# A change to a kernel

A Trainium2 kernel in raw Bass. Each change is traced through the code before it is run; then its result is given, and at the end why.

## The inputs

From the reference program:

~~~python
kernel_name = 'mk_vit_tower_d1_tok_img768_r4_48a25b'
~~~

The reference program's inputs, by name, type and shape:

~~~text
x: float32 [64, 3, 96, 96]
L0_tok_conv_w: float32 [192, 3, 16, 16]
L0_tok_conv_b: float32 [192]
L0_tok_pos_table: float32 [1024, 192]
L0_attn_Wq: float32 [192, 192]
L0_attn_Wk: float32 [192, 192]
L0_attn_bk: float32 [192]
L0_attn_Wv: float32 [192, 192]
L0_attn_bv: float32 [192]
L0_attn_gq: float32 [192]
L0_attn_gk: float32 [192]
L0_attn_Wo: float32 [192, 192]
L0_attn_bo: float32 [192]
L0_ffn_Ws: float32 [192, 9]
L0_ffn_bs: float32 [9]
L0_ffn_W1: float32 [9, 192, 768]
L0_ffn_b1: float32 [9, 768]
L0_ffn_W2: float32 [9, 768, 192]
L0_ffn_b2: float32 [9, 192]
~~~

## The kernel

This version passes the check below. Parts that the changes do not touch are left out, as marked.

~~~python
from contextlib import ExitStack
import concourse.bass as bass
from concourse import mybir
F32 = mybir.dt.float32
I32 = mybir.dt.int32
ALU = mybir.AluOpType
ACT = mybir.ActivationFunctionType
AX = mybir.AxisListType
P = 128
IMAGES, CHANNELS, SIDE = 64, 3, 96
PATCH = 16
GRID = SIDE // PATCH
SEQ = GRID * GRID
TOKENS = IMAGES * SEQ
TILES = TOKENS // P
D = 192
DB = D - P
# ... lines 18 to 27 stand in the diff
EXPERTS = 9
EPS = 1e-5
GROUPS = (TOKENS + (EXPERTS - 1) * (P - 1)) // P
AHEAD = 10
EARLY_ROWS = 4
ROW = D + 2
STEP_IMAGES = 2
ROW_PARTS = ((0, 2), (2, 8), (8, TILES))
STEPS = IMAGES // STEP_IMAGES
BASES_FIRST = 12
PAIR_STEPS = STEPS // 2
SPREAD_LAG, SCORE_LAG, WEIGH_LAG = 6, 7, 8
MIXER_START = TILES + 2
PATCH_END = WEIGH_LAG + PAIR_STEPS
STEP_TOKENS = STEP_IMAGES * SEQ
K3 = TRIPLE * SEQ
TE = TILES * EXPERTS
POS_TABLE_SIDE = 32
# ... lines 46 to 59 stand in the diff
    with ExitStack() as ctx:
        def sb(name, cols, dt=F32):
            return ctx.enter_context(nc.sbuf_tensor(name, [P, cols], dt))
        def sem(name):
            return ctx.enter_context(nc.semaphore(name))
        bank = [ctx.enter_context(nc.psum_tensor(f"bank{i}", [P, 512], F32)) for i in range(4)]
        score_banks = [ctx.enter_context(nc.psum_tensor(f"score_banks{i}", [P, 2 * 512], F32)) for i in range(2)]
        bank += [score_banks[i // 2][:, i % 2 * 512:i % 2 * 512 + 512] for i in range(4)]
        W1A = sb("W1A", EXPERTS * DFF)
        W1B = sb("W1B", EXPERTS * DFF)
        W2 = sb("W2", EXPERTS * FC * D)
        B2 = sb("B2", EXPERTS * D)
# ... lines 72 to 74 left out
        WO = sb("WO", 2 * D)
        WR = sb("WR", 2 * EXPERTS)
        NEGHALF = sb("NEGHALF", 2)
        LOG = sb("LOG", TE)
# ... lines 79 to 81 left out
        IDS = sb("IDS", TILES, I32)
        SLOT_ROWS = sb("SLOT_ROWS", 2 * GROUPS)
        ID = [sb(f"ID{i}", 1, I32) for i in range(2)]
        GROUP_EXPERT = sb("GROUP_EXPERT", GROUPS, I32)
        def const(name, rows=P):
            a, b = CONSTS[name]
            return CST[0:rows, a:b]
# ... lines 89 to 95 left out
        PT = [cut(KC * P) for _ in range(2)]
        CW = cut(KC * D)
        WQKV = [cut(3 * D) for _ in range(2)]
        XN = [cut(D) for _ in range(2)]
        QKN = [cut(4 * P) for _ in range(2)]
        VST = [cut(D) for _ in range(2)]
        marks[0] = 0
        HT = [cut(DFF) for _ in range(2)]
# ... lines 104 to 111 left out
        RT = cut(8 * TE)
        RINGS = sb("RINGS", 3600)
        def ring(at, n):
            return [RINGS[:, at + i * n:at + (i + 1) * n] for i in range(2)]
        nk, ns = 2 * STEP_IMAGES * K3, STEP_IMAGES * TRIPLES * SEQ
        KR = ring(0, nk)
# ... lines 118 to 121 left out
        XT = [sb(f"XT{i}", 2 * P) for i in range(2)]
        V2 = [sb(f"V2{i}", STEP_IMAGES * D) for i in range(2)]
        VS = [sb(f"VS{i}", STEP_IMAGES * TRIPLES * DB) for i in range(2)]
        NP2 = STEP_IMAGES * TRIPLES
        MX = sb("MX", NP2)
        SM = sb("SM", NP2)
# ... lines 128 to 133 stand in the diff
        MVH = [sb(f"MVH{i}", 2) for i in range(2)]
        MVQK = [sb(f"MVQK{i}", 4) for i in range(2)]
        RSH = [sb(f"RSH{i}", 1) for i in range(2)]
        RSQK = [sb(f"RSQK{i}", 2) for i in range(2)]
        VE = sb("VE", 3)
        CB = sb("CB", D)
        SMALL = sb("SMALL", 16 * TILES)
        SMALLE = sb("SMALLE", 8 * EXPERTS)
        GCMP = sb("GCMP", GROUPS * EXPERTS)
# ... lines 143 to 154 left out
        gains_in = sem("gains_in")
        conv_w_in = sem("conv_w_in")
        qkv_w_in = sem("qkv_w_in")
        mixer_w_in = sem("mixer_w_in")
        expert_w_in = sem("expert_w_in")
        patch_in = [sem(f"patch_in{i}") for i in range(2)]
# ... lines 161 to 166 stand in the diff
        h_stats = sem("h_stats")
        h_aggr = sem("h_aggr")
        h_rstd = sem("h_rstd")
        xn_ready = sem("xn_ready")
        h_plus_xn = sem("h_plus_xn")
# ... lines 172 to 191 left out
        denom = sem("denom")
# ... lines 193 to 239 left out
        def two_by_two(e, step, lags, tiles, after=None, counts=None, start=0, outside=0):
            counts = counts or [tiles] * len(lags)
            last = max(lags)
            end = max(lag + count for lag, count in zip(lags, counts))
            first = max(last + 2, outside)
# ... lines 245 to 255 left out
        def one_by_one(step, lags, tiles, after=None, counts=None, start=0):
# ... lines 257 to 263 left out
        def _(sp):
            def h_rows(t0, t1):
                return slice(t0 * D, t1 * D)
            def load_rows(part):
                t0, t1 = ROW_PARTS[part]
                sp.dma_start(H[:, h_rows(t0, t1)], pos[:, h_rows(t0, t1)]).then_inc(pos_in[part], 16)
            sp.dma_start(PT[0], patches[0]).then_inc(patch_in[0], 16)
            sp.dma_start(CW, conv_w).then_inc(conv_w_in, 16)
            sp.dma_start(CB[:], conv_b).then_inc(pos_in[0], 16)
# ... lines 273 to 280 stand in the diff
                sp.dma_start(PT[par], patches[bass.ds(t, 1)].rearrange("a p n -> (a p) n")).then_inc(patch_in[par], 16)
            def store_v(t, par):
                sp.wait_ge(v_copied, t + 1)
                sp.dma_start(v_dram[bass.ds(t * P, P)], VST[par]).then_inc(v_stored[par], 16)
            def load_up(e):
                cols = bass.ds(e * DFF, DFF)
                sp.dma_start(W1A[:, cols], w1[:, cols]).then_inc(expert_w_in, 16)
                sp.dma_start(W1B[0:DB + 1, cols], w1_rest[:, cols]).then_inc(expert_w_in, 16)
            def load_down(e):
                cols = bass.ds(e * FC * D, FC * D)
                sp.dma_start(W2[:, cols], w2[:, cols]).then_inc(expert_w_in, 16)
            def v2_load(p, i, k):
                sp.wait_ge(v_stored[0], 16 * (i + (k + 2) // 2 + 1))
                sp.wait_ge(v_stored[1], 16 * (i + (k + 1) // 2 + 1))
                for par in range(2):
                    a = 2 * p + par
                    if k >= 1:
                        sp.wait_ge(vs_ready, a - 1)
                    for copy in range(TRIPLE):
                        sp.dma_start(V2[par][copy * SEQ:copy * SEQ + SEQ, :].rearrange("p (n d) -> p n d", n=STEP_IMAGES),
                                     v_by_image[:, bass.ds(a * STEP_IMAGES, STEP_IMAGES), :]).then_inc(v2_in[par], 16)
            def load_step(i, ks):
# ... lines 303 to 311 stand in the diff
                    t, par, half = tile_at(i, kp)
                    load_patch(t, par)
                if kv is not None:
                    t, par, half = tile_at(i, kv)
                    store_v(t, par)
# ... lines 317 to 321 left out
            two_by_two(sp, load_step, (0, 4, SPREAD_LAG + 2, TILES - EXPERTS), TILES,
                       counts=(TILES, TILES, PAIR_STEPS, EXPERTS))
            sp.dma_start(B2[:], b2).then_inc(expert_w_in, 16)
            def store_base(t):
                sp.wait_ge(base_ready, t + 1)
                sp.dma_start(out[t * P:t * P + P], BASE[t % 4]).then_inc(out_stored[t % 4], 16)
            for t in range(BASES_FIRST):
                store_base(t)
            sp.wait_ge(scattered, 16 * TILES)
            for r in range(2):
                sp.dma_start(XF[r], packed[r * P:r * P + P]).then_inc(xr_in[r], 16)
            sp.dma_start(SLOT_ROWS[:, :].rearrange("p (g w) -> p g w", w=2),
# ... lines 334 to 336 left out
            def load_group(i, ks):
                n, par, half = tile_at(i, ks[0])
                sp.wait_ge(ffn_t_done, n - 1)
                sp.dma_start(XF[par], packed[bass.ds(n * P, P)]).then_inc(xr_in[par], 16)
            two_by_two(sp, load_group, (0,), GROUPS, start=2)
            for ring4 in range(4):
                sp.wait_ge(out_stored[ring4], 16 * len(range(ring4, TILES, 4)))
            for par in range(2):
                sp.wait_ge(y_added[par], 16 * len(range(par, GROUPS, 2)))
        @block.tensor
        def _(pe):
            ident = const("ident")
            def conv(i, k):
# ... lines 350 to 353 left out
                for c in range(KC):
                    last = pe.matmul(bank[0][:, 0:D], PT[par][:, c * P:c * P + P], CW[:, c * D:c * D + D],
                                     start=c == 0, stop=c == KC - 1)
                last.then_inc(conv_done, 1)
            def transpose_tile(src, dst):
                pe.transpose(dst[:, 0:P], src[:, 0:P], ident)
                return pe.transpose(dst[0:DB, P:2 * P], src[:, P:D], ident)
# ... lines 361 to 365 left out
                if k >= 3:
                    pe.wait_ge(qkT_copied, t - 2)
                transpose_tile(XN[par], bank[1]).then_inc(xt_transposed, 1)
            weighed, projected = [0], [0]
            def project(i, k):
# ... lines 371 to 377 stand in the diff
                x = XT[par]
                pe.matmul(bank[2][:, 0:2 * D], x[:, 0:P], WQKV[0][:, 0:2 * D], start=True, stop=False)
                pe.matmul(bank[2][:, 0:2 * D], x[0:DB + 1, P:2 * P], WQKV[1][0:DB + 1, 0:2 * D], start=False, stop=True).then_inc(qk_done, 1)
                if k >= 1:
                    pe.wait_ge(v_copied, t)
                if weighed[0]:
                    pe.wait_ge(o_copied, weighed[0])
                pe.matmul(bank[3][:, 0:D], x[:, 0:P], WQKV[0][:, 2 * D:3 * D], start=True, stop=False)
                pe.matmul(bank[3][:, 0:D], x[0:DB + 1, P:2 * P], WQKV[1][0:DB + 1, 2 * D:3 * D], start=False, stop=True).then_inc(v_done, 1)
                projected[0] = t + 1
            def transpose_qk(i, k):
# ... lines 389 to 391 left out
                for j in range(4):
                    last = pe.transpose(bank[1][:, j * P:j * P + P], QKN[par][:, j * P:j * P + P], ident)
                last.then_inc(qkT_done, 1)
            def scores(p, par, k):
# ... lines 396 to 399 left out
                for c in range(2):
                    for n in range(STEP_IMAGES):
                        m, to = c * STEP_IMAGES + n, (n * 2 + c) * SEQ
                        for b in range(2):
                            rows = slice(b * DB, b * DB + TW)
                            queries = QK[rows, c * TOKENS + a * STEP_TOKENS + n * SEQ:c * TOKENS + a * STEP_TOKENS + (n + 1) * SEQ]
                            last = pe.matmul(score_banks[par][0:K3, b * 512 + to:b * 512 + to + SEQ],
                                             KR[par][rows, m * K3:(m + 1) * K3], queries, start=True, stop=True)
                last.then_inc(scores_done, 1)
            def weigh_v(p, par):
                a = 2 * p + par
                pe.wait_ge(vs_ready, a + 1)
                pe.wait_ge(v_copied, projected[0])
                if a >= 1:
                    pe.wait_ge(o_copied, a)
                weighed[0] = a + 1
                for c in range(2):
                    for n in range(STEP_IMAGES):
                        for b in range(2):
                            at = (n * TRIPLES + 2 * c + b) * DB
                            m = b * 2 * STEP_IMAGES + n * 2 + c
                            col = D + c * STEP_TOKENS + n * SEQ
                            last = pe.matmul(bank[3][b * DB:b * DB + DB, col:col + SEQ], VS[par][0:K3, at:at + DB],
                                             PR[par][0:K3, m * SEQ:(m + 1) * SEQ], start=True, stop=True)
                last.then_inc(pv_done, 1)
            def patch_step(i, ks):
                kc, kq, kp, kx, k_scores, k_weigh = ks
# ... lines 427 to 430 left out
                if k_weigh is not None:
                    weigh_v(tile_at(i, k_weigh)[0], 0)
                if kq is not None:
                    transpose_qk(i, kq)
                if k_scores is not None:
# ... lines 436 to 450 stand in the diff
                    pe.wait_ge(h2_added, t)
                o = OR[par]
                pe.matmul(bank[0][:, 0:D], o[0:OROWS, 0:P], WO[0:OROWS, 0:D], start=True, stop=False)
                pe.matmul(bank[0][:, 0:D], o[0:OROWS + 1, P:2 * P], WO[0:OROWS + 1, D:2 * D], start=False, stop=True).then_inc(w_done, 1)
            def ffn_up(n, x, first, rest, guard):
                for c in range(FC):
# ... lines 457 to 460 left out
                    last = pe.matmul(bank[3 + g][:, at:at + P], rest[0:DB + 1, c * P:c * P + P], x[0:DB + 1, P:2 * P],
                                     start=False, stop=True)
                    if c % (FC // 2) == FC // 2 - 1:
                        last.then_inc(f1_done, 1)
            def ffn_down(n, par, expert, guard):
                if guard:
                    pe.wait_ge(y_used, n - 1)
                for c in range(FC):
                    if c % (FC // 2) == 0:
                        pe.wait_ge(gelu_done, 2 * n + 1 + c // (FC // 2))
                    last = pe.matmul(bank[6 + par][:, 0:D], HT[par][:, c * P:c * P + P], W2[:, bass.ds((expert * FC + c) * D, D)],
                                     start=c == 0, stop=c == FC - 1)
                last.then_inc(y_done, 1)
            def route(t, par, guard):
# ... lines 475 to 479 left out
                pe.matmul(bank[2][:, 0:EXPERTS], x[:, 0:P], WR[:, 0:EXPERTS], start=True, stop=False)
                pe.matmul(bank[2][:, 0:EXPERTS], x[0:DB + 1, P:2 * P], WR[0:DB + 1, EXPERTS:2 * EXPERTS],
# ... lines 482 to 488 left out
            def mixer_step(i, ks):
                kw, k1, kr, kf, kh = ks
                if kf is not None:
                    t, par, half = tile_at(i, kf)
                    if kf == 0:
                        pe.wait_ge(v_copied, TILES)
                        pe.wait_ge(expert_w_in, 16 * (3 * EXPERTS + 1))
# ... lines 496 to 519 left out
            def count_ranks(s):
                if s == TILES + 1:
                    pe.wait_ge(chosen, 1)
                    onehot = RT[:, 0:TE]
                    pe.wait_ge(h2_added, TILES)
                    pe.matmul(bank[0][:, 0:TE], const("before"), onehot, start=True, stop=True)
                    pe.matmul(bank[2][:, 0:TE], const("ones"), onehot, start=True, stop=True).then_inc(ranks_done, 1)
            mixer_lags = (0, 1, 2, AHEAD, AHEAD + 1)
            def mixer_beside(s):
                if s >= MIXER_START:
                    mixer_step(0, stages(s - MIXER_START, mixer_lags, [TILES] * 5))
                if s == PATCH_END - 1:
                    weigh_v(PAIR_STEPS - 1, 1)
            pe.sem_inc(qkT_done, 2)
            pe.wait_ge(conv_w_in, 16)
            one_by_one(patch_step, (0, 4, 2, 1, SCORE_LAG, WEIGH_LAG), TILES,
                       counts=(TILES,) * 4 + (PAIR_STEPS,) * 2, after=mixer_beside)
            two_by_two(pe, mixer_step, mixer_lags, TILES, count_ranks, start=PATCH_END - MIXER_START)
            def group_step(i, ks):
# ... lines 539 to 546 left out
                if kh is not None:
                    n, par, half = tile_at(i, kh)
                    expert = pe.value_load(GROUP_EXPERT[0:1, bass.ds(n, 1)], min_val=0, max_val=EXPERTS - 1)
                    ffn_down(TILES + n, par, expert, True)
            pe.wait_ge(groups_ready, 1)
            pe.wait_ge(set_up, 6)
            two_by_two(pe, group_step, (0, 1, 2), GROUPS)
        @block.scalar
        def _(act):
            def copy_xt(dst, src):
                act.activation(dst[:, 0:P], src[:, 0:P], ACT.Copy)
                return act.activation(dst[0:DB, P:2 * P], src[0:DB, P:2 * P], ACT.Copy)
            def exp_scores(p, par, k):
                a = 2 * p + par
                act.wait_ge(s_shifted, a + 1)
                if k >= 1:
                    act.wait_ge(pv_done, a - 1)
                act.activation(PR[par][0:K3, :], SB[par][0:K3, :], ACT.Exp, scale=HD ** -0.5).then_inc(exp_done, 1)
            def copy_o(p, par):
                a = 2 * p + par
                act.wait_ge(pv_done, a + 1)
                o = QK[0:OROWS, 0:2 * TOKENS].rearrange("p (c n) -> p c n", c=2)
                act.activation(o[:, :, bass.ds(a * STEP_TOKENS, STEP_TOKENS)],
                               bank[3][0:OROWS, D:D + 2 * STEP_TOKENS].rearrange("p (c n) -> p c n", c=2),
                               ACT.Copy).then_inc(o_copied, 1)
            def patch_step(i, ks):
                kx, kv, kq, k_exp, k_o = ks
                if k_exp is not None:
                    exp_scores(tile_at(i, k_exp)[0], 0, k_exp)
                if k_o is not None:
                    copy_o(tile_at(i, k_o)[0], 0)
                if kq is not None:
                    t, par, half = tile_at(i, kq)
                    act.wait_ge(qkT_done, t + 3)
# ... lines 581 to 594 stand in the diff
                    t, par, half = tile_at(i, kx)
                    act.wait_ge(xt_transposed, t + 1)
                    if kx >= 2:
                        act.wait_ge(v_done, t - 1)
                    copy_xt(XT[par], bank[1]).then_inc(xt_copied, 1)
            def gelu(n, par, guard):
# ... lines 601 to 605 left out
            def mixer_step(i, ks):
                ko, kx, kg = ks
                if kg is not None:
                    t, par, half = tile_at(i, kg)
                    gelu(t, par, kg >= 2)
                if ko is not None:
# ... lines 612 to 618 stand in the diff
                    if ko >= 2:
                        act.wait_ge(w_done, t - 1)
                    o = QK[0:OROWS, 0:2 * TOKENS].rearrange("p (c n) -> p c n", c=2)
                    act.activation(OR[par][0:OROWS, :].rearrange("p (c n) -> p c n", c=2), o[:, :, bass.ds(t * P, P)],
                                   ACT.Copy).then_inc(or_ready, 1)
                if kx is not None:
# ... lines 625 to 630 left out
            def exp_logits(s):
                if s == TILES + 2:
                    act.wait_ge(log_shifted, 1)
                    act.activation(RT[:, 3 * TE:4 * TE], RT[:, 2 * TE:3 * TE], ACT.Exp).then_inc(log_exp, 1)
# ... lines 635 to 638 left out
            two_by_two(act, patch_step, (1, 2, 4, SCORE_LAG, WEIGH_LAG), TILES,
                       counts=(TILES,) * 3 + (PAIR_STEPS,) * 2, after=mixer_beside)
# ... lines 641 to 655 left out
            two_by_two(act, group_step, (0, 1), GROUPS)
        @block.vector
        def _(dve):
            def norm(dst, src, mv, rstd):
                return dve.tensor_scalar(dst, src, mv[:, 0:1], rstd, ALU.subtract, ALU.mult)
            for par in range(2):
# ... lines 662 to 668 stand in the diff
                    p = tile_at(i, k_share)[0]
                    a = 2 * p + d
                    dve.wait_ge(exp_done, a + 1)
                    dve.reduce_sum(SM[0:K3, :], PR[d][0:K3, :].rearrange("p (m q) -> p m q", q=SEQ), axis=AX.X).then_inc(denom, 1)
                if k_max is not None:
                    b = 2 * tile_at(i, k_max)[0] + m
                    dve.wait_ge(scores_done, b + 1)
                    scored = score_banks[m][0:K3, :].rearrange("p (b n) -> p b n", b=2)[:, :, 0:ns // 2]
                    scored = scored.rearrange("p b (m q) -> p b m q", q=SEQ)
                    top = MX[0:K3, :].rearrange("p (b m) -> p b m", b=2)
                    dve.reduce_max(top, scored, axis=AX.X).then_inc(max_ready, 1)
                if k_share is not None:
                    dve.wait_ge(denom, 3 * a + 1)
                    dve.reciprocal(RC[0:K3, :], SM[0:K3, :]).then_inc(denom, 1)
                if k_max is not None:
                    dve.wait_ge(max_ready, b + 1)
                    dve.tensor_tensor(SB[m][0:K3, :].rearrange("p (b m q) -> p b m q", b=2, q=SEQ), scored,
                                      top.unsqueeze(3).to_broadcast([K3, 2, NP2 // 2, SEQ]), ALU.subtract).then_inc(s_shifted, 1)
                if k_share is not None:
# ... lines 688 to 697 stand in the diff
                    t, par, half = tile_at(i, kn)
                    dve.wait_ge(h_rstd, t + 1)
                    if kn >= 2:
                        dve.wait_ge(xt_transposed, t - 1)
                        dve.wait_ge(h_plus_xn, t - 1)
                    norm(XN[par], H[:, bass.ds(t * D, D)], MVH[par], RSH[par][:, 0:1]).then_inc(xn_ready, 1)
                if kq is not None:
                    t, par, half = tile_at(i, kq)
                    dve.wait_ge(qk_rstd, t + 1)
                    dve.wait_ge(qkT_done, t + 1)
                    for j in range(2):
                        padded = QKN[par][:, 2 * j * P:2 * (j + 1) * P].rearrange("p (t w) -> p t w", t=TRIPLES)[:, :, 0:TW]
                        last = norm(padded, bank[2][:, j * D:j * D + D].rearrange("p (t w) -> p t w", t=TRIPLES),
                                    MVQK[par][:, 2 * j:2 * j + 2], RSQK[par][:, j:j + 1])
# ... lines 712 to 720 stand in the diff
                if kh is not None:
                    t, par, half = tile_at(i, kh)
                    if kh in (2, 4, 6, 8):
                        dve.wait_ge(h_set, t // 2 + 1)
                    elif kh == 10:
# ... lines 726 to 728 left out
                    dve.tensor_tensor(h, bank[0][:, 0:D], h, ALU.add).then_inc(h_added, 1)
# ... lines 730 to 736 left out
                if ks_ is not None:
                    t, par, half = tile_at(i, ks_)
                    dve.wait_ge(qk_done, t + 1)
                    for j in range(2):
                        last = dve.bn_stats(STQK[:, 6 * j:6 * j + 6], bank[2][:, j * D:j * D + D])
                    last.then_inc(qk_stats, 1)
                    dve.wait_ge(qk_stats, t + 1)
                    ride(dve)
                    for j in range(2):
                        last = dve.bn_aggr(MVQK[par][:, 2 * j:2 * j + 2], STQK[:, 6 * j:6 * j + 6])
                    last.then_inc(qk_aggr, 1)
            def mixer_step(i, ks):
                kw, kl, kh = ks
                if kw == PATCH_END - MIXER_START:
                    dve.wait_ge(o_copied, STEPS)
                    for par in range(2):
                        dve.memset(XTF[par][DB:DB + 1, P:2 * P], 1.0).then_inc(set_up, 1)
                if kw is not None:
# ... lines 755 to 757 left out
                    dve.tensor_copy(XN2T[DB:DB + 1, bass.ds(t * 2 * P + P, P)], const("ones")[DB:DB + 1])
                    dve.wait_ge(w_done, t + 1)
                    h = H[:, bass.ds(t * D, D)]
                    dve.tensor_tensor(h, bank[0][:, 0:D], h, ALU.add).then_inc(h2_added, 1)
# ... lines 762 to 767 left out
                if kl is not None:
                    t, par, half = tile_at(i, kl)
                    dve.wait_ge(router_done, t + 1)
                    dve.tensor_copy(LOG[:, bass.ds(t * EXPERTS, EXPERTS)], bank[2][:, 0:EXPERTS]).then_inc(log_copied, 1)
# ... lines 772 to 784 left out
                if kh is not None:
                    t, par, half = tile_at(i, kh)
                    dve.wait_ge(y_done, t + 1)
                    dve.tensor_tensor(COMMON[:, :, bass.ds(t * (D // 2), D // 2)],
                                      bank[6 + par][:, 0:D].rearrange("p (g n) -> p g n", g=2),
                                      B2[:, 0:D].rearrange("p (g n) -> p g n", g=2), ALU.add).then_inc(y_used, 1)
# ... lines 791 to 795 left out
            def te(n):
                return RT[:, n * TE:n * TE + TE]
            def by_tile(ap):
                return ap.rearrange("p (t e) -> p t e", e=EXPERTS)
            def by_expert(ap):
                return ap.rearrange("p (e t) -> p e t", t=TILES)
            def over_e(ap):
                return ap.unsqueeze(2).to_broadcast([P, TILES, EXPERTS])
            def over_t(ap):
                return ap.unsqueeze(1).to_broadcast([P, TILES, EXPERTS])
            def small(n):
                return SMALL[:, n * TILES:n * TILES + TILES]
            def per_e(n):
                return SMALLE[:, n * EXPERTS:n * EXPERTS + EXPERTS]
            onehot, scratch, shifted, exped = te(0), te(1), te(2), te(3)
            top, total, prob, inverse, is0, keep, pick = (small(n) for n in range(7))
            counts, running, before = te(4), te(5), te(6)
            def choose():
                dve.wait_ge(log_copied, TILES)
                then(dve.reduce_max(top, by_tile(LOG[:, :]), axis=AX.X))
                dve.tensor_tensor(by_tile(shifted), by_tile(LOG[:, :]), over_e(top), ALU.subtract).then_inc(log_shifted, 1)
                then(dve.tensor_tensor(by_tile(scratch), by_tile(LOG[:, :]), over_e(top), ALU.is_equal))
                then(dve.tensor_tensor(by_tile(scratch), by_tile(scratch), over_t(const("first")), ALU.mult))
                then(dve.reduce_max(pick, by_tile(scratch), axis=AX.X))
                dve.tensor_tensor(by_tile(onehot), over_t(const("first")), over_e(pick), ALU.is_equal).then_inc(chosen, 1)
            def shares():
                dve.wait_ge(log_exp, 1)
                then(dve.reduce_sum(total, by_tile(exped), axis=AX.X))
# ... lines 824 to 826 left out
                then(dve.tensor_tensor(inverse, prob, inverse, ALU.mult))
                then(dve.tensor_scalar(keep, prob, -1.0, 1.0, ALU.mult, ALU.add))
                then(dve.tensor_tensor(inverse, inverse, keep, ALU.subtract))
                then(dve.tensor_tensor(inverse, inverse, is0, ALU.mult))
                then(dve.tensor_tensor(KEEP1[:, :], keep, inverse, ALU.add))
                then(dve.tensor_tensor(inverse, prob, is0, ALU.mult))
                then(dve.tensor_tensor(SHARE[:, :], prob, inverse, ALU.subtract))
                dve.wait_ge(xn2_saved, TILES)
                for place, t0, t1 in ((XN2_EARLY, 0, EARLY_ROWS), (XN2_LATE, EARLY_ROWS, TILES)):
                    rows = place.rearrange("p (t w) -> p t w", w=ROW)
                    dve.tensor_copy(rows[:, :, D], SHARE[:, t0:t1])
                    last = dve.tensor_copy(rows[:, :, D + 1].bitcast(I32), IDS[:, t0:t1])
                last.then_inc(rows_tagged, 1)
            def slots():
                dve.wait_ge(ranks_done, 1)
                then(dve.tensor_copy(by_expert(counts), bank[2][:, 0:TE].rearrange("p (t e) -> p e t", e=EXPERTS)))
                then(dve.tensor_tensor_scan(running, const("keep"), counts, 0.0, ALU.mult, ALU.add))
                then(dve.tensor_tensor(before, running, counts, ALU.subtract))
                then(dve.tensor_tensor(by_expert(scratch), by_expert(running)[:, :, TILES - 1].unsqueeze(2).to_broadcast([P, EXPERTS, TILES]),
                                       const("thresholds").unsqueeze(1).to_broadcast([P, EXPERTS, TILES]), ALU.is_gt))
                then(dve.reduce_sum(per_e(0), by_expert(scratch), axis=AX.X))
                then(dve.memset(per_e(0)[:, 0:1], 0.0))
                then(dve.tensor_tensor_scan(per_e(1), const("ones")[:, 0:EXPERTS], per_e(0), 0.0, ALU.mult, ALU.add))
                then(dve.tensor_tensor(per_e(2), per_e(1), per_e(0), ALU.subtract))
                then(dve.tensor_scalar(per_e(3), per_e(2), float(P), None, ALU.mult))
                then(dve.tensor_tensor(by_expert(before), by_expert(before), per_e(3).unsqueeze(2).to_broadcast([P, EXPERTS, TILES]), ALU.add))
                then(dve.tensor_tensor(by_tile(scratch), bank[0][:, 0:TE].rearrange("p (t e) -> p t e", e=EXPERTS),
                                       before.rearrange("p (e t) -> p t e", t=TILES), ALU.add))
                then(dve.tensor_tensor(scratch, scratch, onehot, ALU.mult))
                then(dve.reduce_sum(top, by_tile(scratch), axis=AX.X))
                then(dve.tensor_scalar(pick, by_tile(onehot)[:, :, 0], float(GROUPS * P), None, ALU.mult))
                then(dve.tensor_tensor(top, top, pick, ALU.add))
                dve.tensor_copy(SLOT[:, :], top).then_inc(slots_ready, 1)
            def group_experts():
                cmp = GCMP[0:1, :].rearrange("p (g e) -> p g e", e=EXPERTS)
                then(dve.tensor_tensor(cmp, per_e(1)[0:1, :].unsqueeze(1).to_broadcast([1, GROUPS, EXPERTS]),
                                       const("groups", 1).unsqueeze(2).to_broadcast([1, GROUPS, EXPERTS]), ALU.is_le))
                then(dve.reduce_sum(SMALL[0:1, 8 * TILES:8 * TILES + GROUPS], cmp, axis=AX.X))
                dve.tensor_scalar(GROUP_EXPERT[0:1, :], SMALL[0:1, 8 * TILES:8 * TILES + GROUPS], float(EXPERTS - 1), None,
                                  ALU.min).then_inc(groups_ready, 1)
            def copy_w1(n, par, guard):
                expert = dve.value_load(GROUP_EXPERT[0:1, bass.ds(n, 1)], min_val=0, max_val=EXPERTS - 1)
# ... lines 869 to 872 left out
                dve.tensor_copy(W1R[par][0:DB + 1, DFF:2 * DFF], W1B[0:DB + 1, cols]).then_inc(w1_copied, 1)
            def base(t):
                if t >= 4:
                    dve.wait_ge(out_stored[t % 4], 16 * (t // 4))
                dve.scalar_tensor_tensor(out=BASE[t % 4].rearrange("p (g n) -> p g n", g=2),
                                         in0=COMMON[:, :, t * (D // 2):(t + 1) * (D // 2)], scalar=KEEP1[:, t:t + 1],
                                         in1=H[:, t * D:t * D + D].rearrange("p (g n) -> p g n", g=2),
                                         op0=ALU.mult, op1=ALU.add).then_inc(base_ready, 1)
# ... lines 881 to 893 left out
            def mixer_beside(s):
                if s == MIXER_START - 1:
                    dve.wait_ge(v_done, TILES)
                    for par in range(2):
                        dve.memset(OR[par][P - 32:P, P:2 * P], 1.0).then_inc(set_up, 1)
                    dve.wait_ge(h_plus_xn, TILES)
                if s >= MIXER_START:
# ... lines 901 to 907 stand in the diff
                if kw is not None:
                    n, par, half = tile_at(i, kw)
                    copy_w1(n, par, True)
                if kh is not None:
                    n, par, half = tile_at(i, kh)
                    expert = dve.value_load(GROUP_EXPERT[0:1, bass.ds(n, 1)], min_val=0, max_val=EXPERTS - 1)
# ... lines 914 to 916 left out
                    dve.tensor_tensor(YR[par], bank[6 + par][:, 0:D], B2[:, bass.ds(expert * D, D)], ALU.add).then_inc(y_used, 1)
# ... lines 918 to 920 left out
                    dve.tensor_scalar(YR[par], YR[par], SLOT_ROWS[:, bass.ds(n * 2, 1)], None, ALU.mult).then_inc(y_scaled, 1)
            two_by_two(dve, group_step, (0, 2), GROUPS, start=2)
        @block.gpsimd
        def _(pool):
            pool.memset(NEGHALF[:, :], -0.5).then_inc(zeroed, 1)
            def add_bias(t0, t1):
                h = H[:, t0 * D:t1 * D].rearrange("p (t d) -> p t d", d=D)
                pool.tensor_tensor(h, h, CB[:, :].unsqueeze(1).to_broadcast([P, t1 - t0, D]), ALU.add).then_inc(h_set, 1)
            pool.wait_ge(pos_in[0], 32)
            add_bias(0, 2)
            def spread(p, par, k):
# ... lines 932 to 934 left out
                for c in range(2):
                    keys = QK[:, bass.ds((2 + c) * TOKENS + a * STEP_TOKENS, STEP_TOKENS)].rearrange("p (n k) -> p n k", k=SEQ)
                    shape = [P, STEP_IMAGES, TRIPLE, SEQ]
                    last = pool.tensor_tensor(KR[par][:, c * nk // 2:(c + 1) * nk // 2].rearrange("p (n h k) -> p n h k", h=TRIPLE, k=SEQ),
                                              keys.unsqueeze(2).to_broadcast(shape),
                                              GM[:, c * TRIPLE:(c + 1) * TRIPLE].unsqueeze(1).unsqueeze(3).to_broadcast(shape), ALU.mult)
                last.then_inc(kr_ready, 1)
            def share(p, par):
                a = 2 * p + par
                pool.wait_ge(denom, 3 * a + 3)
                pool.wait_ge(v2_in[par], 16 * TRIPLE * (p + 1))
                pool.tensor_tensor(VS[par][0:K3, :].rearrange("p (m w) -> p m w", w=DB)[:, :, 0:TW].rearrange("p m (h d) -> p m h d", d=HD),
                                   V2[par][0:K3, :].rearrange("p (m h d) -> p m h d", h=TRIPLE, d=HD),
                                   R2[par][0:K3, :].rearrange("p (m h) -> p m h", h=TRIPLE).unsqueeze(3).to_broadcast([K3, NP2, TRIPLE, HD]),
                                   ALU.mult).then_inc(vs_ready, 1)
# ... lines 950 to 956 left out
            def patch_step(i, ks):
# ... lines 958 to 960 left out
                if kx is not None:
# ... lines 962 to 964 left out
                    pool.tensor_tensor(h, h, XN[par], ALU.add).then_inc(h_plus_xn, 1)
# ... lines 966 to 971 left out
                if kh is not None:
# ... lines 973 to 977 left out
                    pool.tensor_scalar(VE[:, 0:1], MVH[par][:, 1:2], EPS, None, ALU.add).then_inc(ve_h, 1)
# ... lines 979 to 984 left out
                if kq is not None:
# ... lines 986 to 990 left out
                    pool.tensor_scalar(VE[:, 1:3], MVQK[par].rearrange("p (j s) -> p j s", s=2)[:, :, 1], EPS, None, ALU.add).then_inc(ve_qk, 1)
# ... lines 992 to 1001 left out
            def zero_packed():
                zeros = RINGS[:, 4 * DFF - ROW:4 * DFF]
                pool.wait_ge(o_copied, STEPS)
                pool.memset(zeros[:, 0:D + 1], 0.0).then_inc(zeroed, 1)
                pool.memset(zeros[:, D + 1:ROW].bitcast(I32), TOKENS).then_inc(zeroed, 1)
                pool.wait_ge(zeroed, 3)
                pool.dma_start(packed.rearrange("(g p) d -> p g d", p=P),
                               zeros.unsqueeze(1).to_broadcast([P, GROUPS, ROW])).then_inc(packed_zeroed, 16)
            def mixer_step(i, ks):
                kh, = ks
                if kh is not None:
# ... lines 1013 to 1017 left out
                    pool.tensor_scalar(VE[:, 0:1], MVH[par][:, 1:2], EPS, None, ALU.add).then_inc(ve_h, 1)
# ... lines 1019 to 1023 left out
                    rows = xn2_rows(t)[:, 0:D] if isinstance(t, int) else XN2_LATE[:, bass.ds((t - EARLY_ROWS) * ROW, D)]
                    pool.tensor_copy(rows, XR[par]).then_inc(xn2_saved, 1)
# ... lines 1026 to 1029 left out
            two_by_two(pool, patch_step, (0, 2, 1, SPREAD_LAG, SCORE_LAG, WEIGH_LAG), TILES,
                       counts=(TILES,) * 3 + (PAIR_STEPS,) * 3, after=mixer_beside)
# ... lines 1032 to 1036 left out
            for t in range(TILES):
                pool.indirect_dma_start(packed, bass.IndirectOffsetOnAxis(ap=SLOT[:, t:t + 1], axis=0),
                                        xn2_rows(t), None,
                                        bounds_check=GROUPS * P - 1, oob_is_err=False).then_inc(scattered, 16)
            def group_step(i, ks):
# ... lines 1042 to 1051 left out
                pool.indirect_dma_start(out, bass.IndirectOffsetOnAxis(ap=ID[par][:, 0:1], axis=0), YR[par], None,
                                        bounds_check=TOKENS - 1, oob_is_err=False,
                                        compute_op=ALU.add).then_inc(y_added[par], 16)
# ... lines 1055 to 1057 left out
            two_by_two(pool, group_step, (0,), GROUPS)
def _consts(np):
    c = np.zeros((P, NCONST), np.float32)
    def put(name, value):
        a, b = CONSTS[name]
        c[:, a:b] = value
    put("ident", np.eye(P))
    put("before", np.triu(np.ones((P, P)), 1))
    put("ones", 1.0)
    put("first", np.arange(EXPERTS, 0, -1))
    put("thresholds", np.arange(TILES) * P)
# ... lines 1069 to 1076 stand in the diff
    at = np.searchsorted(edges, np.arange(0.0, 1.0 - 1e-06, 1.0 / GRID, dtype=np.float32), side="right")
    return (at[:, None] * POS_TABLE_SIDE + at).reshape(-1)
def kernel(**inputs):
    import numpy as np
    import concourse.bacc as _bacc
    from concourse.bass_utils import run_bass_kernel_spmd as _run
    g = {k: np.asarray(v) for k, v in inputs.items()}
    def with_row(w, b):
        return np.concatenate([w, b[None]], axis=0)
# ... lines 1086 to 1102 stand in the diff
        "conv_w": g["L0_tok_conv_w"].reshape(D, KC, P).transpose(2, 1, 0).reshape(P, KC * D),
# ... lines 1104 to 1111 stand in the diff
        "w2": g["L0_ffn_W2"].reshape(EXPERTS, FC, P, D).transpose(2, 0, 1, 3).reshape(P, EXPERTS * FC * D),
        "b2": np.tile(g["L0_ffn_b2"].reshape(1, -1), (P, 1)),
        "consts": _consts(np),
        "ids": np.arange(TOKENS, dtype=np.int32).reshape(TILES, P).T,
    }
    arrays = {f"in_{k}": np.ascontiguousarray(v) for k, v in arrays.items()}
    nc = _bacc.Bacc("TRN2", target_bir_lowering=False, num_devices=1)
    args = [nc.dram_tensor(k, v.shape, mybir.dt.from_np(v.dtype), kind="ExternalInput").ap() for k, v in arrays.items()]
    out = nc.dram_tensor("out", (TOKENS, D), F32, kind="ExternalOutput").ap()
    vit_kernel(nc, *args, out)
    r = _run(nc, [arrays], core_ids=[0])
    return r.results[0]["out"].reshape(IMAGES, SEQ, D)
~~~

## The check

Each version is built for the chip and then run in the instruction-level simulator with its race detector on. The run must end, and the outputs must be finite and agree with the reference within bounds. A version can fail by a data race, a semaphore race, a deadlock, NaN or inf, wrong values, a read of memory that it has not written, or a refusal by the build. The simulator fills memory that was never written with NaN and refuses most reads of bytes that still belong to an earlier tile.

## Change 1, to the kernel above

~~~diff
--- before.py
+++ after.py
@@ -18,10 +18,12 @@
 PIXELS = CHANNELS * PATCH * PATCH
 KC = PIXELS // P
 HEADS, HD = 12, 16
+HEADS_A = P // HD
 TRIPLE = 3
 TRIPLES = HEADS // TRIPLE
 TW = TRIPLE * HD
 OROWS = P - HD
+CLEARED = 6
 DFF = 768
 FC = DFF // P
 FH = DFF // 2
@@ -46,14 +48,14 @@
 CONSTS = {}
 _at = 0
 for _name, _n in (("ident", P), ("before", P), ("ones", P), ("first", EXPERTS), ("thresholds", TILES),
-                  ("groups", GROUPS), ("keep", TE), ("heads", TRIPLE),
-                  ("places", TRIPLE)):
+                  ("groups", GROUPS), ("keep", TE), ("heads_a", HEADS_A), ("heads_b", HEADS - HEADS_A),
+                  ("parity", 2)):
     CONSTS[_name] = (_at, _at + _n)
     _at += _n
 NCONST = _at
 def tile_at(i, k):
     return 2 * i + k, k % 2, i + k // 2
-def vit_kernel(nc, patches, conv_w, conv_b, pos, w_qkv, w_o, gains, w_router, w1, w1_rest, w2, b2, consts, ids, out):
+def vit_kernel(nc, patches, conv_w, conv_b, pos, w_qkv, w_o, gq, gk, w_router, w1, w1_rest, w2, b2, consts, ids, out):
     packed = nc.dram_tensor("packed_tokens", (GROUPS * P, ROW), F32, kind="Internal").ap()
     v_dram = nc.dram_tensor("v_rows", (TOKENS, D), F32, kind="Internal").ap()
     v_by_image = v_dram.rearrange("(n k) d -> k n d", k=SEQ)
@@ -128,6 +130,8 @@
         RC = sb("RC", NP2)
         R2 = [sb(f"R2{i}", TRIPLE * NP2) for i in range(2)]
         GAIN = sb("GAIN", 4)
+        HM = sb("HM", TRIPLE)
+        PM = sb("PM", TRIPLE)
         GM = sb("GM", 2 * TRIPLE)
         STH = sb("STH", 6)
         STQK = sb("STQK", 12)
@@ -161,6 +165,7 @@
         gains_ready = sem("gains_ready")
         set_up = sem("set_up")
         cleared = sem("cleared")
+        masks = sem("masks")
         h_set = sem("h_set")
         conv_done = sem("conv_done")
         h_added = sem("h_added")
@@ -273,8 +278,12 @@
             load_rows(0)
             sp.dma_start(PT[1], patches[1]).then_inc(patch_in[1], 16)
             sp.dma_start(CST[:], consts).then_inc(consts_in, 16)
-            sp.dma_start(WQKV[0], w_qkv[0:P]).then_inc(qkv_w_in, 16)
-            sp.dma_start(WQKV[1][0:DB + 1], w_qkv[P:D + 1]).then_inc(qkv_w_in, 16)
+            for rows, n in ((slice(0, P), P), (slice(P, D + 1), DB + 1)):
+                w = WQKV[rows.start // P][0:n]
+                sp.dma_start(w[:, 0:D], w_qkv[rows, 0:D]).then_inc(qkv_w_in, 16)
+                sp.dma_start(w[:, D:D + P], w_qkv[rows, D + DB:2 * D]).then_inc(qkv_w_in, 16)
+                sp.dma_start(w[:, D + P:2 * D], w_qkv[rows, D:D + DB]).then_inc(qkv_w_in, 16)
+                sp.dma_start(w[:, 2 * D:3 * D], w_qkv[rows, 2 * D:3 * D]).then_inc(qkv_w_in, 16)
             load_rows(1)
             def load_patch(t, par):
                 sp.wait_ge(conv_done, t - 1)
@@ -303,9 +312,14 @@
                 kp, kv, k2, ke = ks
                 if kp == 4:
                     load_rows(2)
-                    sp.dma_start(GAIN[:], gains).then_inc(gains_in, 16)
+                    sp.wait_ge(cleared, CLEARED)
+                    for j, g in enumerate((gq, gk)):
+                        for t in range(TRIPLES):
+                            b, c = t % 2, t // 2
+                            sp.dma_start(GAIN[b * DB:b * DB + TW, 2 * j + c:2 * j + c + 1], g[t * TW:(t + 1) * TW]).then_inc(gains_in, 16)
                 if kp == 7:
-                    for dst, src in ((WO[:], w_o), (WR[:, 0:EXPERTS], w_router[0:P]), (WR[0:DB + 1, EXPERTS:2 * EXPERTS], w_router[P:D + 1])):
+                    for dst, src in (*((WO[t % 2 * DB:t % 2 * DB + TW, t // 2 * D:t // 2 * D + D], w_o[t * TW:(t + 1) * TW]) for t in range(TRIPLES)),
+                                     (WO[OROWS:OROWS + 1, D:2 * D], w_o[D:D + 1]), (WR[:, 0:EXPERTS], w_router[0:P]), (WR[0:DB + 1, EXPERTS:2 * EXPERTS], w_router[P:D + 1])):
                         sp.dma_start(dst, src).then_inc(mixer_w_in, 16)
                     sp.dma_start(IDS[:], ids).then_inc(mixer_w_in, 16)
                 if kp is not None and kp >= 2:
@@ -371,7 +385,7 @@
                 t, par, half = tile_at(i, k)
                 pe.wait_ge(xt_copied, t + 1)
                 if k == 0:
-                    pe.wait_ge(qkv_w_in, 32)
+                    pe.wait_ge(qkv_w_in, 128)
                     pe.wait_ge(set_up, 2)
                 if k >= 1:
                     pe.wait_ge(qk_normed, t)
@@ -436,15 +450,15 @@
                     scores(tile_at(i, k_scores)[0], 1, k_scores)
                 if kp is not None:
                     project(i, kp)
+                if k_weigh is not None and k_weigh != PAIR_STEPS - 1:
+                    weigh_v(tile_at(i, k_weigh)[0], 1)
                 if kx is not None:
                     transpose_xn(i, kx)
-                if k_weigh is not None and k_weigh != PAIR_STEPS - 1:
-                    weigh_v(tile_at(i, k_weigh)[0], 1)
             def project_o(i, k):
                 t, par, half = tile_at(i, k)
                 pe.wait_ge(or_ready, t + 1)
                 if k == 0:
-                    pe.wait_ge(mixer_w_in, 16 * 4)
+                    pe.wait_ge(mixer_w_in, 16 * 8)
                     pe.wait_ge(set_up, 4)
                     pe.wait_ge(h_added, TILES)
                 if k >= 1:
@@ -581,14 +595,14 @@
                     qk = QK[:, :].rearrange("p (j n) -> p j n", j=4)
                     act.activation(qk[:, :, bass.ds(t * P, P)], bank[1][:, 0:4 * P].rearrange("p (j n) -> p j n", j=4),
                                    ACT.Copy).then_inc(qkT_copied, 1)
+                if k_exp is not None:
+                    exp_scores(tile_at(i, k_exp)[0], 1, k_exp)
                 if kv is not None:
                     t, par, half = tile_at(i, kv)
                     act.wait_ge(v_done, t + 1)
                     if kv >= 2:
                         act.wait_ge(v_stored[par], 16 * half)
                     act.activation(VST[par], bank[3][:, 0:D], ACT.Copy).then_inc(v_copied, 1)
-                if k_exp is not None:
-                    exp_scores(tile_at(i, k_exp)[0], 1, k_exp)
                 if k_o is not None:
                     copy_o(tile_at(i, k_o)[0], 1)
                 if kx is not None:
@@ -612,7 +626,6 @@
                     t, par, half = tile_at(i, ko)
                     if ko == 0:
                         act.wait_ge(v_done, TILES)
-                        act.wait_ge(set_up, 4)
                     if ko <= AHEAD:
                         last = ((t + 1) * P - 1) // STEP_TOKENS
                         act.wait_ge(o_copied, last + 1)
@@ -662,7 +675,9 @@
                 dve.memset(XT[par][DB:DB + 1, P:2 * P], 1.0).then_inc(set_up, 1)
                 dve.memset(QKN[par], 0.0).then_inc(cleared, 1)
                 dve.memset(VS[par][:, :], 0.0).then_inc(cleared, 1)
-            dve.wait_ge(cleared, 4)
+            for t in (GAIN, WO):
+                dve.memset(t[:, :], 0.0).then_inc(cleared, 1)
+            dve.wait_ge(cleared, CLEARED)
             dve.wait_ge(h_set, 1)
             def attention_step(i, m, k_max, d, k_share):
                 if k_share is not None:
@@ -688,10 +703,12 @@
                     dve.wait_ge(denom, 3 * a + 2)
                     if k_share >= 1:
                         dve.wait_ge(vs_ready, a - 1)
+                    if k_share == 0:
+                        dve.wait_ge(masks, 4)
                     shape = [K3, 2, NP2 // 2, TRIPLE]
                     dve.tensor_tensor(R2[d][0:K3, :].rearrange("p (m b h) -> p b m h", b=2, h=TRIPLE),
                                       RC[0:K3, :].rearrange("p (b m) -> p b m", b=2).unsqueeze(3).to_broadcast(shape),
-                                      const("places", K3).unsqueeze(1).unsqueeze(1).to_broadcast(shape), ALU.mult).then_inc(denom, 1)
+                                      PM[0:K3, :].unsqueeze(1).unsqueeze(1).to_broadcast(shape), ALU.mult).then_inc(denom, 1)
             def patch_step(i, ks):
                 kh, kn, ks_, kq, k_max, k_share = ks
                 if kn is not None:
@@ -712,9 +729,15 @@
                     last.then_inc(qk_normed, 1)
                 if kh == 4:
                     dve.wait_ge(consts_in, 16)
-                    dve.wait_ge(gains_in, 16)
+                    dve.wait_ge(gains_in, 128)
+                    heads = const("heads_a")
+                    dve.tensor_tensor(HM[:, :], heads[:, 0:TRIPLE], heads[:, DB // HD:DB // HD + TRIPLE], ALU.add).then_inc(masks, 1)
+                    dve.tensor_copy(PM[0:K3, 0:2], const("parity", K3)).then_inc(masks, 1)
+                    dve.reduce_sum(PM[0:K3, 2:3], const("parity", K3), axis=AX.X).then_inc(masks, 1)
+                    dve.wait_ge(masks, 3)
+                    dve.tensor_scalar(PM[0:K3, 2:3], PM[0:K3, 2:3], -1.0, 1.0, ALU.mult, ALU.add).then_inc(masks, 1)
                     for c in range(2):
-                        last = dve.tensor_scalar(GM[:, c * TRIPLE:(c + 1) * TRIPLE], const("heads"), GAIN[:, c:c + 1],
+                        last = dve.tensor_scalar(GM[:, c * TRIPLE:(c + 1) * TRIPLE], HM[:, :], GAIN[:, c:c + 1],
                                                  GAIN[:, 2 + c:3 + c], ALU.mult, ALU.mult)
                     last.then_inc(gains_ready, 1)
                 attention_step(i, 0, k_max, 1, k_share)
@@ -901,7 +924,7 @@
                     mixer_step(0, stages(s - MIXER_START, mixer_lags, [TILES] * 3))
             two_by_two(dve, patch_step, (0, 1, 2, 3, SCORE_LAG, WEIGH_LAG), TILES,
                        counts=(TILES,) * 4 + (PAIR_STEPS,) * 2, after=mixer_beside)
-            dve.wait_ge(mixer_w_in, 16 * 4)
+            dve.wait_ge(mixer_w_in, 16 * 8)
             two_by_two(dve, mixer_step, mixer_lags, TILES, after_routing, start=PATCH_END - MIXER_START)
             def group_step(i, ks):
                 kw, kh = ks
@@ -1069,8 +1092,9 @@
     put("groups", np.arange(GROUPS))
     put("keep", np.tile(np.arange(TILES) > 0, EXPERTS))
     row = np.arange(P)[:, None]
-    put("heads", row % DB // HD == np.arange(TRIPLE))
-    put("places", row // SEQ == np.arange(TRIPLE))
+    put("heads_a", row // HD == np.arange(HEADS_A))
+    put("heads_b", row // HD == np.arange(HEADS - HEADS_A))
+    put("parity", row // SEQ == np.arange(2))
     return c
 def _position_rows(np):
     edges = np.arange(1.0 / POS_TABLE_SIDE, 1.0, 1.0 / POS_TABLE_SIDE, dtype=np.float32)
@@ -1086,17 +1110,11 @@
     x = g["x"].reshape(IMAGES, CHANNELS, GRID, PATCH, GRID, PATCH).transpose(1, 3, 5, 0, 2, 4)
     x = x.reshape(KC, P, TILES, P).transpose(2, 1, 0, 3).reshape(TILES, P, KC * P)
     zero = np.zeros((D,), np.float32)
-    w_qkv = np.concatenate([with_row(g["L0_attn_Wq"].T, zero), with_row(g["L0_attn_Wk"].T, g["L0_attn_bk"]),
+    w_k = with_row(g["L0_attn_Wk"].T, g["L0_attn_bk"])
+    w_qkv = np.concatenate([with_row(g["L0_attn_Wq"].T, zero), w_k[:, P:D], w_k[:, 0:P],
                             with_row(g["L0_attn_Wv"].T, g["L0_attn_bv"])], axis=1)
     pos = g["L0_tok_pos_table"][_position_rows(np)]
     pos = np.tile(pos, (IMAGES, 1)).reshape(TILES, P, D).transpose(1, 0, 2).reshape(P, TILES * D)
-    def padded(w):
-        out = np.zeros((TRIPLES, DB, w.shape[1]), np.float32)
-        out[:, 0:TW] = w.reshape(TRIPLES, TW, -1)
-        return out.reshape(2, P, -1)
-    w_o = padded(g["L0_attn_Wo"].T)
-    w_o[1, OROWS] = g["L0_attn_bo"]
-    gains = np.concatenate([padded(g[n][:, None])[c] for n in ("L0_attn_gq", "L0_attn_gk") for c in range(2)], axis=1)
     w1 = g["L0_ffn_W1"].transpose(1, 0, 2).reshape(D, EXPERTS * DFF)
     arrays = {
         "patches": x,
@@ -1104,8 +1122,9 @@
         "conv_b": np.tile(g["L0_tok_conv_b"], (P, 1)),
         "pos": pos,
         "w_qkv": w_qkv,
-        "w_o": w_o.transpose(1, 0, 2).reshape(P, 2 * D),
-        "gains": gains,
+        "w_o": with_row(g["L0_attn_Wo"].T, g["L0_attn_bo"]),
+        "gq": g["L0_attn_gq"][:, None],
+        "gk": g["L0_attn_gk"][:, None],
         "w_router": with_row(g["L0_ffn_Ws"], g["L0_ffn_bs"]),
         "w1": w1[0:P],
         "w1_rest": with_row(w1[P:D], g["L0_ffn_b1"].reshape(-1)),
~~~

### Trace

1. The diff in order:
   - Constants: `HEADS_A = 8` and `CLEARED = 6`. The table swaps `heads`/`places` for `heads_a` (8), `heads_b` (4) and `parity` (2). The arguments `gq, gk` replace `gains`.
   - SBUF gains `HM` and `PM`; there is a new semaphore `masks`.
   - sp: eight `qkv_w_in` loads, eight `GAIN` pieces after `cleared`, and split `WO` loads on `mixer_w_in`.
   - pe: `qkv_w_in` 128 and `mixer_w_in` 128. `weigh_v(.., 1)` moves ahead of `transpose_xn`.
   - act: `exp_scores(.., 1)` moves ahead of the V copy. `act.wait_ge(set_up, 4)` is removed.
   - dve: memsets of `GAIN` and `WO`, `masks` work building `HM` and `PM`, `R2` from `PM`, and `mixer_w_in` 128.
   - host: `parity` and heads tables, K columns swapped, unpadded `w_o`, `gq`, `gk`.

2. K columns. The host lays K as `w_k[:, P:D]` (64 columns at 192..255) and then `w_k[:, 0:P]` (128 columns at 256..383). sp loads `w[:, D:D + P]` from `D + DB:2 * D`, that is 256..383, so SBUF 192..319 hold K 0..127. `w[:, D + P:2 * D]` comes from 192..255, K 128..191. The natural order is restored. The loop makes 2 × 4 DMAs at 16 each = 128, which matches the wait. The second pass has rows 128..192, n = 65, `WQKV[1][0:65]`, which fits.

3. GAIN. There are 2 × 4 DMAs of [48, 1], giving 128, matching `dve.wait_ge(gains_in, 128)`. Rows are b*64..b*64+47 and the column is 2j+c. Is the zero fill ordered before them? dve increments `cleared` four times in the par loop and twice for `(GAIN, WO)`, six in all, and sp waits for six before the first piece. The unloaded rows 48..63 and 112..127 are zero, so `GM` there is a finite zero.

4. WO. Four pieces at rows 0..47 and 64..111 and columns 0 or 192, a bias row 112 at `D:2 * D`, two WR pieces and IDS make 8, so 128 agrees with both waits. The `WO` memset is covered by the sp wait at kp == 4, which precedes kp == 7 in sp's program. Rows 48..63 are zero, as the former padding was.

5. Masks. `heads_a` columns 0:3 plus 4:7: rows 0..47 give heads 0..2, rows 64..111 give heads 4..6, the same pattern as `row % 64 // 16` on those rows. `HM` rows 48..63 (head 3) are 0. `parity` marks rows 0..35 and 36..71; `1 - sum` marks 72..107, which is the third place. The `PM` third column is reduced, waited by `masks` 3, and then rewritten. The first three masks increments are all on VectorE, and the wait for 3 needs all of them. `HM` is read after that wait, and `PM` is read after `masks` 4. Nothing is stale here. Is `kh == 4` ahead of `k_share == 0`? It is: lag 0 at step 4 against lag 7 at the earliest.

6. The moved PE and ACT work. First the schedules. For PE, step s has kp = s-2, k_scores = s-7, k_weigh = s-8. For ACT, kv = s-2, k_exp = s-7, k_o = s-8. Question: does any wait on one engine now look to an instruction placed later on the other?
   - `exp_scores(p, 1, k)` has a = 2p+1 and, for k >= 1, `act.wait_ge(pv_done, a - 1)`, i.e. 2p.
   - `weigh_v(p, par)` increments `pv_done` once each, so the count 2p needs `weigh_v(p-1, 1)`, the one that last read `PR[1]`.
   - `weigh_v` waits `pe.wait_ge(v_copied, projected[0])`, and `project` sets `projected[0] = t + 1`.

7. First trips. At s = 7: ACT exp has p = 0 and k = 0, no `pv_done` wait, and no weigh work on PE. ACT then copies V tile 5. This trip closes, since scores 1 stands before `project` on PE.

8. s = 8 on PE: `weigh_v(0, 0)` waits `v_copied` 6 (tile 5 projected, copied in ACT's step 7), so it runs and `pv_done` = 1. Then come transpose_qk, scores(1, 1) and `project` tile 6. Its `o_copied` wait for 1 is met by ACT's early `copy_o(0, 0)`, and `projected[0]` = 7. Then `weigh_v(0, 1)` waits `v_copied` >= 7.
   s = 8 on ACT, new order: exp(1, 0) waits `pv_done` 1, met; `copy_o(0, 0)`; the qk copy; then exp(1, 1) with a = 3 waits `pv_done` >= 2. Only after it comes the V copy of tile 6, the seventh `v_copied` increment.

9. Is there another source? `pv_done` is used unbiased (`copy_o` waits a+1), and `v_copied` likewise (`store_v` waits t+1). The only printed producer of `pv_done` 2 is `weigh_v(0, 1)`, and of `v_copied` 7 the ACT copy behind exp(1, 1). So PE waits for ACT's V copy while ACT waits, ahead of that copy, for PE's `pv_done`. ACT is a strict FIFO, so the copy cannot overtake. In the old order the V copy preceded exp(1, 1), which let PE finish `weigh_v(0, 1)`. The cycle holds on every schedule.

10. The PE move alone: `transpose_xn` later in the step feeds only ACT's `copy_xt`, which is last in ACT's step. `weigh_v(.., 1)` needs `vs_ready`, from DVE and pool work. The DVE call for the other half stands in omitted lines, so that path is not closed here, but the cycle of step 9 does not need it.

11. Removed `act.wait_ge(set_up, 4)`. DVE's `memset(OR[par][P - 32:P, P:2 * P], 1.0)` covers rows 96..127, and ACT writes `OR[par][0:OROWS]`, rows 0..111. Rows 96..111 of columns 128..255 overlap. Both sides wait on `v_done` for TILES, but nothing printed orders memset before copy, so this is a possible data race. It lies at step 19 (`MIXER_START - 1`) and after, well behind step 8.

12. Weighing. Layouts, masks, counts and host arrays hold. Two faults stand: the PE/ACT cycle at step 8, certain, and the unordered `OR` writes much later. The cycle is met first, so the forecast is a hang.

Verdict before the run: it deadlocks (chance of passing: 3 in 100).

### Result

The version deadlocked.

~~~text
DeadlockException: Deadlock detected!
simulate(): machine quiescent with 10 timeline(s) still parked — deadlock:
  Core 0: ACT waits for PE, PE waits for ACT.
  The program has branches, so an instruction said to be still to come may never run.
  Core 0: ACT is stuck at I-2988 (Activation, kernel.py:578): pv_done (Sem148) is 1 and must be >= 2. PE I-712 (Matmult, kernel.py:436) would add 1, but comes 8 instructions after I-704, where PE is stuck; 30 more instructions would add to it.
  Core 0: PE is stuck at I-704 (EventSemaphore, just before kernel.py:436): v_copied (Sem127) is 6 and must be >= 7. ACT I-2991 (Activation, kernel.py:605) would add 1, but comes 2 instructions after I-2988, where ACT is stuck; 5 more instructions would add to it.
  Core 0: PL is stuck at I-5165 (EventSemaphore, just before kernel.py:969): denom (Sem144) is 9 and must be >= 12. DVE I-3831 (TensorReduce, kernel.py:687) would add 1, but DVE is stuck at it; 50 more instructions would add to it.
  Core 0: DVE is stuck at I-3831 (TensorReduce, kernel.py:687): exp_done (Sem143) is 3 and must be >= 4. ACT I-2988 (Activation, kernel.py:578) would add 1, but ACT is stuck at it; 16 more instructions would add to it.
  Core 
~~~

## Trying a fix

Step 9's cycle: ACT I-2988, `exp_scores(1, 1)`, has `pv_done` 1 of 2; PE I-704, before `weigh_v(0, 1)`, has `v_copied` 6 of 7. DVE and PL wait downstream. The V copy must precede that exp again. Step 11's `OR` overlap also needs its `set_up` wait.

~~~diff
--- before.py
+++ after.py
@@ -596,6 +596,4 @@
                     act.activation(qk[:, :, bass.ds(t * P, P)], bank[1][:, 0:4 * P].rearrange("p (j n) -> p j n", j=4),
                                    ACT.Copy).then_inc(qkT_copied, 1)
-                if k_exp is not None:
-                    exp_scores(tile_at(i, k_exp)[0], 1, k_exp)
                 if kv is not None:
                     t, par, half = tile_at(i, kv)
@@ -604,4 +602,6 @@
                         act.wait_ge(v_stored[par], 16 * half)
                     act.activation(VST[par], bank[3][:, 0:D], ACT.Copy).then_inc(v_copied, 1)
+                if k_exp is not None:
+                    exp_scores(tile_at(i, k_exp)[0], 1, k_exp)
                 if k_o is not None:
                     copy_o(tile_at(i, k_o)[0], 1)
@@ -627,4 +627,5 @@
                     if ko == 0:
                         act.wait_ge(v_done, TILES)
+                        act.wait_ge(set_up, 4)
                     if ko <= AHEAD:
                         last = ((t + 1) * P - 1) // STEP_TOKENS
~~~

At step 8 ACT now copies V tile 6 before `exp_scores(1, 1)`, so PE gets `v_copied` 7 and ACT then gets `pv_done` 2. PE keeps its new order: `copy_xt` already followed `copy_o(.., 1)` on ACT, so nothing printed needs the earlier `transpose_xn`. The restored wait orders the two `OR` memsets before the copies. The risk is a dependence in left-out DVE or pool lines, or a later fault that the hang hid. Chance of passing: 90 in 100.

The patched version passed the check.

The patched version passed in the simulator; it was not run on a chip. Together the hunks cure the hang: ACT again increments `v_copied` before the wait for `pv_done`. They give up the early `exp_scores(.., 1)` on ACT and keep the PE move and the new loads and masks. The `set_up` hunk was not tested alone, so the run does not prove that it was needed, and the try's "also needs" is not shown. It orders ACT's first `OR` copy after the memsets.

## Why change 1 failed

The rule comes from the code's waits plus each engine taking its stream in order; the Trainium skill's PSUM page calls the ScalarE queue strict FIFO. Before the change, the V copy stood ahead of `exp_scores(.., 1)`, so PE could always pass the `v_copied` wait in `weigh_v(.., 1)`. A chip would hang as well, since the two waits depend on no timing.

The trace in hindsight. Steps 8 and 9 decided it, and they hold. One step is false. Step 10 says `transpose_xn` "feeds only ACT's `copy_xt`", yet `norm` on DVE also has `dve.wait_ge(xt_transposed, t - 1)`. That wait asks for a count from an earlier step, so the PE move does not starve it. Step 10 left the PE move open because the other DVE half is left out; the patched version keeps the move and passed the check. The `OR` overlap of step 11, rows 96..111, is real in the printed slices, but the run never reached it, and step 12 is too firm in counting it as a fault that stands. ACT's `mixer_beside` and the order inside the step helpers are left out. If ACT's first mixer step follows its patch work of step 20, `exp_scores(13, 0)` has already waited for `s_shifted` 27, which DVE adds in its own step 20, behind the memsets of step 19. The removed wait may then have been redundant; the patched version restores it.

To carry over. When an instruction with a wait moves ahead of a semaphore's producer on the same engine, follow that wait to the other engine's stream and check, with real counts for each trip on which both waits are made, that nothing before its increment waits for the displaced producer.
